# A change to a kernel

A Trainium2 kernel in raw Bass. Each change is traced through the code before it is run; then its result is given, and at the end why.

## The inputs

From the reference program:

~~~python
kernel_name = 'mk_xattn_ffn_d1_seqx_r8_c86f24'
~~~

The reference program's inputs, by name, type and shape:

~~~text
x: float32 [16, 128, 256]
ctx_1024: float32 [16, 128, 128]
fside_BxSx2_0: float32 [16, 128, 2]
L0_xattn_Wq: float32 [256, 256]
L0_xattn_Wkv: float32 [128, 512]
L0_xattn_Wout: float32 [256, 256]
L0_xattn_bout: float32 [256]
L0_ffn_gate_w: float32 [256, 8]
L0_ffn_gate_b: float32 [8]
L0_ffn_w1: float32 [8, 256, 1024]
L0_ffn_b1: float32 [8, 1024]
L0_ffn_w2: float32 [8, 1024, 256]
L0_ffn_b2: float32 [8, 256]
~~~

## The kernel

This version passes the check below. Parts that the changes do not touch are left out, as marked.

~~~python
from contextlib import ExitStack
import math
import numpy as np
import concourse.bass as bass
from concourse import mybir
F32 = mybir.dt.float32
F16 = mybir.dt.float16
I32 = mybir.dt.int32
ALU = mybir.AluOpType
ACT = mybir.ActivationFunctionType
AX = mybir.AxisListType
P = 128
B = 16
D = 256
DC = D // P
CD = 128
H = 32
HD = D // H
SLOT = 32
ROWT = P // SLOT
HG = H // ROWT
UNITS = 8
UH = H // UNITS
VW = SLOT
HALF = UNITS // 2
NPB = 2
E = 8
F = 1024
FC = F // P
EPS = 1e-5
QS = 64.0
XS = 64.0
WS = 256.0
MROW = 3 * HD
EXP_SCALE = 1.0 / (QS * QS * math.sqrt(HD))
# ... lines 36 to 41 stand in the diff
def rsqrt(eng, var, y, t, ti, done, base):
    n = [0]
    def chain(ins):
        n[0] += 1
        ins.then_inc(done, 1)
        eng.wait_ge(done, base + n[0])
    chain(eng.tensor_scalar(t[:, 0], var, EPS, None, ALU.add))
    chain(eng.tensor_copy(t[:, 1], t[:, 0].bitcast(I32)))
    chain(eng.tensor_scalar(ti, t[:, 1], -0.5, RSQRT_MAGIC, ALU.mult, ALU.add))
    guess = ti.bitcast(F32)
    for i in range(3):
        y_in = guess if i == 0 else y
        chain(eng.tensor_tensor(t[:, 1], y_in, y_in, ALU.mult))
        chain(eng.tensor_tensor(t[:, 2], t[:, 1], t[:, 0], ALU.mult))
        chain(eng.tensor_scalar(t[:, 2], t[:, 2], -0.5, 1.5, ALU.mult, ALU.add))
        chain(eng.tensor_tensor(y, y_in, t[:, 2], ALU.mult))
def build(nc, x, ctx_in, pos, wq, wkv, wout, bout, gate_w, gate_b, w1, b1, w2, b2, out):
    with ExitStack() as ctx:
        def sb(name, shape, dt):
            return ctx.enter_context(nc.sbuf_tensor(name, shape, dt))
        x1 = sb("x1", [P, B * D], F32)
        logits = sb("logits", [P, B, E], F32)
        w1h = sb("w1h", [P, E * DC * F], F16)
        w1l = sb("w1l", [P, E * DC * F], F16)
        w2h = sb("w2h", [P, E * FC * D], F16)
        w2l = sb("w2l", [P, E * FC * D], F16)
        ident = sb("ident", [P, P], F32)
        ident16 = sb("ident16", [P, P], F16)
        x2_dram = nc.dram_tensor("x2_dram", (B * P, 2 * D), F16, kind="Internal").ap()
        y_dram = nc.dram_tensor("y_dram", (2 * B * P + TILES * P, D), F32, kind="Internal").ap()
        attention(nc, x, ctx_in, pos, wq, wkv, wout, bout, gate_w, gate_b, w1, w2,
                  x1, logits, w1h, w1l, w2h, w2l, ident, ident16, x2_dram)
        experts(nc, b1, b2, out, x1, logits, w1h, w1l, w2h, w2l, ident, ident16, x2_dram, y_dram)
def attention(nc, x, ctx_in, pos, wq, wkv, wout, bout, gate_w, gate_b, w1, w2,
              x1, logits, w1h, w1l, w2h, w2l, ident, ident16, x2_dram):
    w1_chunks = w1.rearrange("e (k p) f -> (e k) p f", p=P)
    w2_chunks = w2.rearrange("e (h c p) d -> (e h) p c d", p=P, h=2)
    with ExitStack() as ctx:
        def sb(name, shape, dt):
            return ctx.enter_context(nc.sbuf_tensor(name, shape, dt))
# ... lines 82 to 85 left out
        wq_sb = sb("wq_sb", [P, DC, D], F32)
        wkv_sb = sb("wkv_sb", [P, 2 * D], F32)
        wout_sb = sb("wout_sb", [P, DC, D], F32)
        bout_bc = sb("bout_bc", [P, D], F32)
        gw_sb = sb("gw_sb", [P, DC, E], F32)
        gb_bc = sb("gb_bc", [P, E], F32)
        pos_sb = sb("pos_sb", [P, B, 2], F32)
        cos8 = sb("cos8", [P, B * HD], F32)
        sin8 = sb("sin8", [P, B * HD], F32)
        bn1 = sb("bn1", [P, 6], F32)
        mv1 = sb("mv1", [P, B * 2], F32)
        rs1 = sb("rs1", [P, B], F32)
        nt1 = sb("nt1", [P, 3, B], F32)
        nt1i = sb("nt1i", [P, B], I32)
        bn2 = sb("bn2", [P, 6], F32)
# ... lines 101 to 107 stand in the diff
        xT = sb("xT", [P, 3, P], F32)
        qk = sb("qk", [P, 2, D], F32)
        qkc = sb("qkc", [P, 2, D], F32)
        qks = sb("qks", [P, 2, D], F32)
        qx = [sb(f"qx{i}", [P, H, SLOT], F16) for i in range(2)]
        kx = sb("kx", [P, H, SLOT], F16)
        qT = [sb(f"qT{i}", [P, HG, P], F16) for i in range(2)]
        kT = [sb(f"kT{i}", [P, HG, P], F16) for i in range(2)]
# ... lines 116 to 120 left out
        attn = sb("attn", [P, D], F32)
        turned = sb("turned", [P, DC, P], F32)
        x1b = sb("x1b", [P, D], F32)
        x2f = sb("x2f", [P, D], F32)
        x2 = sb("x2", [P, 2, 2 * D], F16)
        w1_stage = sb("w1_stage", [P, F], F32)
        w2_stage = sb("w2_stage", [P, F], F32)
        ang, turns, turns_i, sincos = [o_sb[0][:, i * P:(i + 1) * P].rearrange("p (k n) -> p k n", k=2) for i in range(4)]
        turns_i = turns_i.bitcast(I32)
        s_bank = [bank(f"s_bank{i}", [P, 512], F32) for i in range(2)]
        t_bank = [bank(f"t_bank{i}", [P, 512], F32) for i in range(2)]
        o_bank = bank("o_bank", [P, HALF * P], F32)
# ... lines 133 to 155 stand in the diff
            return 8 * b + (16 if par == 0 else 8)
        def run_steps(eng, step):
            for s in range(-1, 2):
                step(s, s % 2)
            with eng.Fori(1, B // 2 - 1) as pair:
                step(2 * pair, 0)
# ... lines 162 to 164 left out
        def has(b):
            return not isinstance(b, int) or 0 <= b < B
        def peeled(s):
            return isinstance(s, int)
        block = ctx.enter_context(nc.Block())
        @block.sync
        def _(sp):
            sp.dma_start(pos_sb[:], pos.rearrange("b p c -> p b c")).then_inc(pos_loaded, 16)
            sp.dma_start(x1[:, :].rearrange("p (b d) -> p b d", b=B),
                         x.rearrange("b p d -> p b d")).then_inc(x_loaded, 16)
            sp.dma_start(wq_sb[:], wq.rearrange("(c p) n -> p c n", p=P)).then_inc(small_loaded, 16)
            sp.dma_start(wkv_sb[:], wkv).then_inc(small_loaded, 16)
            wout_heads = wout.rearrange("(a i j d) n -> a j i d n", a=2, i=UH, d=HD)
            for u in range(UNITS):
                sp.dma_start(wout_sb[(u % HALF) * SLOT:(u % HALF + 1) * SLOT, u // HALF, :],
                             wout_heads[u % 2, u // 2]).then_inc(small_loaded, 16)
            sp.dma_start(gw_sb[:], gate_w.rearrange("(c p) n -> p c n", p=P)).then_inc(small_loaded, 16)
            sp.dma_start(bout_bc[:], bout.rearrange("(a d) -> a d", a=1).to_broadcast([P, D])).then_inc(small_loaded, 16)
            sp.dma_start(gb_bc[:], gate_b.rearrange("(a d) -> a d", a=1).to_broadcast([P, E])).then_inc(small_loaded, 16)
            def step(s, par):
                if has(s + 2):
                    if not peeled(s) or s >= 0:
                        sp.wait_ge(pe_xT, count(s, 1))
                    sp.dma_start(ctx_sb[:, par, :], ctx_in[s + 2] if peeled(s) else ctx_in[bass.ds(s + 2, 1)].rearrange("a p c -> (a p) c")).then_inc(ctx_loaded[par], 16)
                if has(s + 1):
                    if has(s):
                        sp.wait_ge(act_w, count(s, 2))
                        sp.wait_ge(pool_w, count(s, 2))
                    c = s + 1
                    one = w1_chunks[c] if peeled(s) else w1_chunks[bass.ds(c, 1)].rearrange("a p f -> (a p) f")
                    two = w2_chunks[c] if peeled(s) else w2_chunks[bass.ds(c, 1)].rearrange("a p c d -> (a p) c d")
                    sp.dma_start(w1_stage[:], one).then_inc(w1_loaded, 16)
                    sp.dma_start(w2_stage[:].rearrange("p (c d) -> p c d", d=D), two).then_inc(w2_loaded, 16)
                b = s - 2
                if has(b):
                    sp.wait_ge(pool_x2lo, count(b, 1))
                    sp.dma_start(x2_dram[bass.ds(b * P, P), :], x2[:, par, :]).then_inc(x2_stored[par], 16)
            sp.dma_start(ctx_sb[:, 0, :], ctx_in[0]).then_inc(ctx_loaded[0], 16)
            run_steps(sp, step)
            for i in range(2):
                sp.wait_ge(x2_stored[i], 16 * (B // 2))
        @block.gpsimd
        def _(pool):
            pool.memset(ident[:], 0.0).then_inc(setup_p, 1)
            pool.wait_ge(setup_p, 1)
            pool.affine_select(out=ident[:], in_=ident[:], compare_op=ALU.not_equal, fill=1.0, base=0,
                               pattern=[[-1, P]], channel_multiplier=1).then_inc(setup_p, 1)
            pool.wait_ge(setup_p, 2)
            pool.tensor_copy(ident16[:], ident[:]).then_inc(consts_ready, 1)
            pool.memset(qx[0][:], 0.0)
            pool.memset(qx[1][:], 0.0)
# ... lines 216 to 219 left out
            pool.memset(kx[:, :, MROW], QS).then_inc(slots_ready, 1)
            def alone():
                pool.wait_ge(consts_ready, 1)
            def add_bias(b):
                pool.wait_ge(dve_xhat, count(b, 1))
                alone()
                xb = x1[:, bass.ds(b * D, D)]
                pool.tensor_tensor(xb, xb, bout_bc[:], ALU.add).then_inc(pool_xb, 1)
            def step(s, par):
                b = s + 1
                if has(b):
                    pool.wait_ge(act_qk, count(b, 1))
                    if peeled(b) and b == 0:
                        pool.wait_ge(tables_ready, 1)
                    if not peeled(b) or b >= 1:
                        pool.wait_ge(act_hi, count(b - 1, 1))
                    for i in range(2):
                        src = qk[:, i, :].rearrange("p (h d) -> p h d", d=HD)
                        for dst, table in ((qkc, cos8), (qks, sin8)):
                            tab = table[:, bass.ds(b * HD, HD)].rearrange("p (a d) -> p a d", a=1).to_broadcast([P, H, HD])
                            pool.tensor_tensor(dst[:, i, :].rearrange("p (h d) -> p h d", d=HD), src, tab,
                                               ALU.mult).then_inc(pool_mul, 1)
                    pool.wait_ge(pool_mul, count(b, 4))
                    pairs_c = qkc[:].rearrange("p i (n e) -> p (i n) e", e=2)
# ... lines 244 to 254 stand in the diff
                    q4 = qx[1 - par][:].rearrange("p h (k d) -> p h k d", d=HD)
                    k4 = kx[:].rearrange("p h (k d) -> p h k d", d=HD)
                    pool.tensor_tensor(q4[:, :, 2, :], qkc[:, 0, :].rearrange("p (h d) -> p h d", d=HD), q4[:, :, 0, :],
# ... lines 258 to 263 stand in the diff
                    pool.tensor_tensor(w1l[:, bass.ds(s * F, F)], w1_stage[:], w1h[:, bass.ds(s * F, F)],
                                       ALU.subtract).then_inc(pool_w, 1)
                    pool.wait_ge(act_w, count(s, 2))
                    alone()
                    pool.tensor_tensor(w2l[:, bass.ds(s * F, F)], w2_stage[:], w2h[:, bass.ds(s * F, F)],
                                       ALU.subtract).then_inc(pool_w, 1)
                if has(s + 2):
                    add_bias(s + 2)
            pool.wait_ge(small_loaded, 16 * (5 + UNITS))
# ... lines 273 to 275 left out
        def _(act):
            act.wait_ge(setup_v, 12)
            act.activation(sincos[:], ang[:], ACT.Sin).then_inc(setup_a, 1)
            def exp_unit(b, u):
                act.wait_ge(pe_st, count(b, UNITS, u + 1))
                if not peeled(b) or b * UNITS + u >= NPB:
                    act.wait_ge(pe_av, count(b, UNITS, u + 1 - NPB))
                act.activation(probs[u % NPB][:], t_bank[u % 2][:], ACT.Exp, scale=EXP_SCALE).then_inc(act_exp, 1)
            def split_weights(s, k):
                stage, hi, ready = ((w1_stage, w1h, 1), (w2_stage, w2h, 2))[k]
                act.wait_ge(dve_ws, count(s, 2, ready))
                act.copy(hi[:, bass.ds(s * F, F)], stage[:]).then_inc(act_w, 1)
            def step(s, par):
                b = s + 1
                def values(k):
                    act.wait_ge(pe_av, count(s - 1, UNITS, (k + 1) * HALF))
                    if not peeled(s - 1) or s - 1 >= 1:
                        act.wait_ge(pe_oT, count(s - 2, 2, k + 1))
                    act.copy(o_sb[k][:], o_bank[:]).then_inc(act_o, 1)
                for u in range(UNITS):
# ... lines 296 to 299 left out
                    if u == 0 and has(b):
                        act.wait_ge(pe_xT, count(b, 1))
                        if not peeled(b) or b >= 1:
                            act.wait_ge(pe_v, count(b - 1, 1))
                        act.copy(xT[:], m0[:, 0:3 * P].rearrange("p (c t) -> p c t", c=3)).then_inc(act_xT, 1)
                    if u == 0 and has(s - 2):
                        c = s - 2
                        act.wait_ge(pe_attnT, count(c, 1))
# ... lines 308 to 332 stand in the diff
                        if not peeled(b) or b >= 1:
                            act.wait_ge(pe_tk, count(b - 1, 1))
                        if not peeled(b) or b >= 2:
                            act.wait_ge(pe_tq2, count(b - 2, 1))
                        q4 = qx[1 - par][:].rearrange("p h (k d) -> p h k d", d=HD)
                        k4 = kx[:].rearrange("p h (k d) -> p h k d", d=HD)
                        qr = qkc[:, 0, :].rearrange("p (h a d) -> p h a d", a=1, d=HD).to_broadcast([P, H, 2, HD])
# ... lines 340 to 345 stand in the diff
                    act.wait_ge(pe_v, count(b, 1))
                    if not peeled(b) or b >= 2:
# ... lines 348 to 356 stand in the diff
            n = [0]
            def chain(ins):
                n[0] += 1
                ins.then_inc(setup_v, 1)
                dve.wait_ge(setup_v, n[0])
            dve.wait_ge(pos_loaded, 16)
# ... lines 363 to 366 left out
            chain(dve.tensor_scalar(ang[:, 1, :], ang[:, 0, :], math.pi / 2, None, ALU.add))
            chain(dve.tensor_scalar(turns_i[:], ang[:], 1.0 / TWO_PI, None, ALU.mult))
            chain(dve.tensor_copy(turns[:], turns_i[:]))
            chain(dve.scalar_tensor_tensor(ang[:], turns[:], -TWO_PI, ang[:], ALU.mult, ALU.add))
            for sign, cmp in ((-1.0, ALU.is_gt), (1.0, ALU.is_lt)):
                chain(dve.tensor_scalar(turns[:], ang[:], -sign * math.pi, sign * TWO_PI, cmp, ALU.mult))
                chain(dve.tensor_tensor(ang[:], ang[:], turns[:], ALU.add))
            chain(dve.tensor_scalar(ang[:], ang[:], math.pi, -math.pi, ALU.min, ALU.max))
            dve.wait_ge(x_loaded, 16)
            for b in range(B):
                chain(dve.bn_stats(bn1[:], x1[:, b * D:(b + 1) * D]))
# ... lines 378 to 380 left out
            rsqrt(dve, var1, rs1[:], nt1, nt1i[:], setup_v, base)
            n[0] = base + RSQRT_OPS
            dve.wait_ge(setup_a, 1)
            c2 = cos8[:].rearrange("p (n e) -> p n e", e=2)
            s2 = sin8[:].rearrange("p (n e) -> p n e", e=2)
            dve.tensor_scalar(c2[:, :, 0], sincos[:, 1, :], QS, None, ALU.mult)
            dve.tensor_scalar(c2[:, :, 1], sincos[:, 1, :], QS, None, ALU.mult)
            dve.tensor_scalar(s2[:, :, 0], sincos[:, 0, :], QS, None, ALU.mult)
            dve.tensor_scalar(s2[:, :, 1], sincos[:, 0, :], -QS, None, ALU.mult).then_inc(tables_ready, 1)
# ... lines 390 to 395 stand in the diff
            mx_units = mx[:].rearrange("p (k g j) -> p k g j", k=2, j=ROWT)
            def divide(b, k):
                oT = m2[:].rearrange("p (n c) -> p n c", c=VW)
                dve.wait_ge(pe_oT, count(b, 2, k + 1))
                dve.reciprocal(recip[:], oT[:, :, HD]).then_inc(dve_rec, 1)
                dve.wait_ge(dve_rec, count(b, 2, k + 1))
                if k == 0 and (not peeled(b) or b >= 1):
                    dve.wait_ge(pe_attnT, count(b - 1, 1))
                dve.tensor_tensor(attn[:, k * P:(k + 1) * P].rearrange("p (n d) -> p n d", d=HD), oT[:, :, 0:HD],
                                  recip[:].rearrange("p (n a) -> p n a", a=1).to_broadcast([P, HALF * UH, HD]),
                                  ALU.mult).then_inc(dve_norm, 1)
            def step(s, par):
                for u in range(UNITS):
                    if has(s):
                        dve.wait_ge(pe_s, count(s, UNITS, u + 1))
                        if u == 0 and (not peeled(s) or s >= 1):
                            dve.wait_ge(dve_m, count(s - 1, 1))
# ... lines 413 to 433 stand in the diff
                        dve.tensor_scalar(mv2[:, 0:1], st2[:, 0:1], 0.5, None, ALU.mult)
                        dve.scalar_tensor_tensor(st2[:, 3:4], st2[:, 2:3], 0.25, st2[:, 2:3], ALU.mult, ALU.mult).then_inc(dve_stats, 1)
                        dve.wait_ge(dve_stats, count(b, 3, 2))
                        dve.scalar_tensor_tensor(mv2[:, 1:2], st2[:, 1:2], 1.0 / D, st2[:, 3:4], ALU.mult, ALU.add).then_inc(dve_stats, 1)
# ... lines 438 to 470 stand in the diff
            run_steps(dve, step)
        @block.tensor
        def _(pe):
            pe.wait_ge(consts_ready, 1)
            pe.wait_ge(small_loaded, 16 * (5 + UNITS))
            def pack_T(dst, src, done):
                for g in range(HG):
                    last = pe.transpose(dst[:, g * P:(g + 1) * P],
                                        src[:, g * ROWT:(g + 1) * ROWT, :].rearrange("p h d -> p (h d)"), ident16[:])
                last.then_inc(done, 1)
            def av(b, par, u):
                pe.wait_ge(act_exp, count(b, UNITS, u + 1))
                if u == 0:
                    pe.wait_ge(act_v, count(b, 1))
                if u % HALF == 0:
                    k = u // HALF
                    if not peeled(b) or b >= 1 or k == 1:
                        pe.wait_ge(act_o, count(b, 2, k))
                for i in range(UH):
                    h = ((u % 2) * UH + i) * ROWT + u // 2
                    last = pe.matmul(o_bank[SLOT * i:SLOT * (i + 1), (u % HALF) * P:(u % HALF + 1) * P],
                                     v[par][:, h, :], probs[u % NPB][:, i * P:(i + 1) * P], start=True, stop=True)
                last.then_inc(pe_av, 1)
            def turn_values(b, k):
                pe.wait_ge(act_o, count(b, 2, k + 1))
                for n in range(HALF):
                    last = pe.transpose(m2[:, n * P:(n + 1) * P], o_sb[k][:, n * P:(n + 1) * P], ident[:])
                last.then_inc(pe_oT, 1)
            def scores(out_bank, stat, mov, rows, u, done):
                j = u // 2
                for i in range(UH):
                    g = (u % 2) * UH + i
# ... lines 503 to 517 stand in the diff
                            pe.wait_ge(dve_tq2, count(b, 1))
                        if not peeled(b) or b * UNITS + u >= 2:
                            pe.wait_ge(act_exp, count(b, UNITS, u - 1))
# ... lines 521 to 613 stand in the diff
    with ExitStack() as ctx:
        def sb(name, shape, dt):
            return ctx.enter_context(nc.sbuf_tensor(name, shape, dt))
        def bank(name, shape, dt):
            return ctx.enter_context(nc.psum_tensor(name, shape, dt))
        def sem(name):
# ... lines 620 to 624 left out
        iota_i = sb("iota_i", [P, P], I32)
        iota_f = sb("iota_f", [P, P], F32)
        mark_i = sb("mark_i", [P, B], I32)
        marks = sb("marks", [P, 2, B], F32)
        pad_i = sb("pad_i", [P, TILES], I32)
# ... lines 630 to 647 left out
        slot_i = sb("slot_i", [P, 2, B], I32)
        place_i = sb("place_i", [P, 2, B], I32)
        place = sb("place", [P, 2, B], F32)
        tile_of = sb("tile_of", [P, 2, B], F32)
        tile_hot = sb("tile_hot", [P, 2, B, TILES], F16)
# ... lines 653 to 685 left out
        sems = {n: sem("e_" + n) for n in names}
        (consts, ranks_in, loaded, shifted, exp_ready, routed, ranks_ready, tile_eq_ready, b1_ready,
         tile_hot_ready, place_hot_ready, marks_in, ids_ready, pe_b1, table_ready, pool_hot, pool_tokens, pool_rows,
         pe_x, pe_h, pe_y, dve_x, dve_hi, dve_lo, dve_y, act_h, combined, stored) = [sems[n] for n in names]
# ... lines 690 to 697 left out
        def run_tiles(eng, step, engine=None, table=None, most=0):
# ... lines 699 to 720 left out
        def _(sp):
            sp.dma_start(b1_rows[:], b1.rearrange("e (c p) -> (e c) p", p=P)).then_inc(loaded, 16)
            sp.dma_start(b2_bc[:], b2.rearrange("(a e) d -> a (e d)", a=1).to_broadcast([P, E * D])).then_inc(loaded, 16)
# ... lines 724 to 732 left out
        def _(pool):
# ... lines 734 to 749 left out
            def column(dst, ids, i, done):
                pool.wait_ge(consts, CONSTS)
                pool.tensor_copy(dst[:], ids[:, bass.ds(i, 1)]).then_inc(done, 1)
# ... lines 753 to 756 left out
            def step(i, par, _):
                if within(i + 3):
# ... lines 759 to 763 left out
                    pool.indirect_dma_start(out=xg[tp][:], out_offset=None, in_=x2_dram,
                                            in_offset=bass.IndirectOffsetOnAxis(ap=tile_tokens[tp][:], axis=0)).then_inc(x_gathered[tp], 16)
# ... lines 766 to 774 left out
        def _(act):
# ... lines 776 to 779 left out
            def step(i, par, at):
# ... lines 781 to 783 left out
                for k in range(2):
# ... lines 785 to 787 left out
                    for c in range(4):
                        f = 4 * k + c
                        last = act.activation(h[1 - par][:, f * P:(f + 1) * P], h_bank[2 * (1 - par) + k][:, c * P:(c + 1) * P],
                                              ACT.Gelu_apprx_tanh, bias=b1T[:, bass.ds(at[1] + f, 1)], scale=1.0 / (XS * WS))
                    last.then_inc(act_h, 1)
            run_tiles(act, step, mybir.EngineType.Activation, b1_at, (E - 1) * FC)
            for b in range(B):
                act.wait_ge(combined, b + 1)
                act.dma_start(out[b], x1[:, b * D:(b + 1) * D]).then_inc(stored, 16)
            act.wait_ge(stored, 16 * B)
        @block.vector
        def _(dve):
            n = [0]
            def chain(ins):
                n[0] += 1
                ins.then_inc(routed, 1)
                dve.wait_ge(routed, n[0])
            full = [P, B, E]
            chain(dve.tensor_reduce(top[:], logits[:], AX.X, ALU.max))
            dve.tensor_tensor(prob[:], logits[:], bc(top[:], full, 2), ALU.subtract).then_inc(shifted, 1)
# ... lines 808 to 822 left out
            dve.tensor_tensor(chosen[:], first[:], second[:], ALU.add).then_inc(ranks_in, 1)
# ... lines 824 to 891 left out
            dve.wait_ge(loaded, 32)
            dve.wait_ge(table_ready, 3)
            def step(i, par, at):
                def split(t, tp, k):
                    half = slice(k * 512, (k + 1) * 512)
                    dve.wait_ge(act_h, count(t, 2, k + 1))
                    if k == 0 and (not isinstance(t, int) or t >= 2):
                        dve.wait_ge(pe_y, t - 1)
                    dve.tensor_scalar(hh[tp][:, half], h[tp][:, half], XS, None, ALU.mult).then_inc(dve_hi, 1)
                    dve.wait_ge(dve_hi, count(t, 2, k + 1))
                    dve.scalar_tensor_tensor(hl[tp][:, half], h[tp][:, half], XS, hh[tp][:, half],
                                             ALU.mult, ALU.subtract).then_inc(dve_lo, 1)
# ... lines 904 to 913 left out
                if within(i):
# ... lines 915 to 917 left out
                    dve.scalar_tensor_tensor(y[par][:], y_bank[par][:, 0:D], 1.0 / (XS * WS), b2_bc[:, bass.ds(at[0], D)],
                                             ALU.mult, ALU.add).then_inc(dve_y, 1)
            run_tiles(dve, step, mybir.EngineType.DVE, b2_at, (E - 1) * D)
            for b in range(B):
                q, j = divmod(b, QB)
                xb = x1[:, b * D:(b + 1) * D]
# ... lines 924 to 926 left out
                dve.scalar_tensor_tensor(xb, yq[q % 2][:, 1, j], weight[1][:, b:b + 1], xb, ALU.mult, ALU.add).then_inc(combined, 1)
        @block.tensor
        def _(pe):
            pe.wait_ge(loaded, 32)
            pe.transpose(h_bank[0][:, 0:E * FC], b1_rows[:], ident[0:E * FC, 0:E * FC]).then_inc(pe_b1, 1)
# ... lines 932 to 936 left out
            for k in range(2):
                pe.wait_ge(tile_hot_ready, k + 1)
                for b in range(B):
                    pe.wait_ge(place_hot_ready, k * B + b + 1)
                    last = pe.matmul(y_bank[1][:, 0:TILES], place_hot[:, k, b, :], tile_hot[:, k, b, :],
                                     start=(k == 0 and b == 0), stop=(k == 1 and b == B - 1))
            last.then_inc(marks_in, 1)
# ... lines 944 to 946 left out
            def step(i, par, at):
# ... lines 948 to 950 left out
                for f in range(FC):
                    k, c = divmod(f, 4)
                    if within(t):
# ... lines 954 to 956 left out
                        for m, (w, x, d) in enumerate(terms):
                            last = pe.matmul(h_bank[2 * tp + k][:, c * P:(c + 1) * P],
                                             w[:, bass.ds(at[1] + (d * F + f * P), P)], xgT[tp][:, x + d, :],
                                             start=(m == 0), stop=(m == len(terms) - 1))
                        if c == 3:
                            last.then_inc(pe_h, 1)
                    if f == 3 and within(i + 2):
# ... lines 964 to 966 left out
                        for n in range(2 * DC):
                            last = pe.transpose(x_bank[:, n * P:(n + 1) * P], xg[par][:, n * P:(n + 1) * P], ident16[:])
                        last.then_inc(pe_x, 1)
                    if within(i):
# ... lines 971 to 974 left out
                        for m, (a, w) in enumerate(((hh, w2h), (hl, w2h), (hh, w2l))):
                            last = pe.matmul(y_bank[par][:, 0:D], a[par][:, f * P:(f + 1) * P],
                                             w[:, bass.ds(at[0] + f * D, D)],
                                             start=(f == 0 and m == 0), stop=(f == FC - 1 and m == 2))
                if within(i):
                    last.then_inc(pe_y, 1)
# ... lines 981 to 1002 left out
~~~

## The check

Each version is built for the chip and then run in the instruction-level simulator with its race detector on. The run must end, and the outputs must be finite and agree with the reference within bounds. A version can fail by a data race, a semaphore race, a deadlock, NaN or inf, wrong values, a read of memory that it has not written, or a refusal by the build. The simulator fills memory that was never written with NaN and refuses most reads of bytes that still belong to an earlier tile.

## Change 1, to the kernel above

~~~diff
--- before.py
+++ after.py
@@ -36,6 +36,7 @@
 TWO_PI = 2.0 * math.pi
 TILES = 2 * B + E - 1
 RSQRT_OPS = 15
+CHAIN2 = 11
 RSQRT_MAGIC = float(0x5F3759DF)
 def count(b, per, k=None):
     return b * per + (per if k is None else k)
@@ -101,7 +102,7 @@
         st2 = sb("st2", [P, 4], F32)
         mv2 = sb("mv2", [P, 2], F32)
         rs2 = sb("rs2", [P, 1], F32)
-        nt2 = sb("nt2", [P, 3, 1], F32)
+        nt2 = sb("nt2", [P, 3], F32)
         nt2i = sb("nt2i", [P, 1], I32)
         ctx_sb = sb("ctx_sb", [P, 2, CD], F32)
         xhat = sb("xhat", [P, D], F32)
@@ -133,23 +134,21 @@
         m0 = bank("m0", [P, 512], F32)
         m1 = bank("m1", [P, 512], F32)
         m2 = bank("m2", [P, 512], F32)
+        m0_16 = m0[:, :].bitcast(F16)
         m1_16 = m1[:, :].bitcast(F16)
-        m2_16 = m2[:, :].bitcast(F16)
         names = """consts_ready setup_v setup_a setup_p x_loaded pos_loaded small_loaded
         w1_loaded w2_loaded tables_ready slots_ready
         pe_xT pe_qk pe_v pe_tk pe_tq1 pe_tq2 pe_s pe_st pe_av pe_oT pe_attnT pe_out pe_x2T pe_gate
-        act_xT act_qk act_v act_hi act_exp act_o act_attnT act_x2hi act_x2T act_w
-        dve_ws dve_max dve_m dve_tk dve_tq1 dve_tq2 dve_rec dve_norm dve_x1 dve_bn dve_stats dve_gate
-        dve_xhat pool_xb pool_mul pool_rope pool_lo dve_chain dve_x2 pool_x2lo pool_w
-        stored""".split()
+        act_xT act_qk act_v act_tk act_x1 act_hi act_exp act_o act_attnT act_x2hi act_x2T act_w
+        dve_ws dve_max dve_m dve_tq1 dve_tq2 dve_rec dve_norm dve_x1 dve_bn dve_stats dve_gate
+        dve_xhat pool_xb pool_mul pool_rope pool_lo dve_chain dve_x2 pool_x2lo pool_w""".split()
         sems = {n: sem(n) for n in names}
         (consts_ready, setup_v, setup_a, setup_p, x_loaded, pos_loaded, small_loaded,
          w1_loaded, w2_loaded, tables_ready, slots_ready,
          pe_xT, pe_qk, pe_v, pe_tk, pe_tq1, pe_tq2, pe_s, pe_st, pe_av, pe_oT, pe_attnT, pe_out, pe_x2T, pe_gate,
-         act_xT, act_qk, act_v, act_hi, act_exp, act_o, act_attnT, act_x2hi, act_x2T, act_w,
-         dve_ws, dve_max, dve_m, dve_tk, dve_tq1, dve_tq2, dve_rec, dve_norm, dve_x1, dve_bn, dve_stats, dve_gate,
-         dve_xhat, pool_xb, pool_mul, pool_rope, pool_lo, dve_chain, dve_x2, pool_x2lo, pool_w,
-         stored) = [sems[n] for n in names]
+         act_xT, act_qk, act_v, act_tk, act_x1, act_hi, act_exp, act_o, act_attnT, act_x2hi, act_x2T, act_w,
+         dve_ws, dve_max, dve_m, dve_tq1, dve_tq2, dve_rec, dve_norm, dve_x1, dve_bn, dve_stats, dve_gate,
+         dve_xhat, pool_xb, pool_mul, pool_rope, pool_lo, dve_chain, dve_x2, pool_x2lo, pool_w) = [sems[n] for n in names]
         ctx_loaded = [sem(f"ctx_loaded{i}") for i in range(2)]
         x2_stored = [sem(f"x2_stored{i}") for i in range(2)]
         def paired(b, par):
@@ -244,11 +243,6 @@
                     pairs_s = qks[:].rearrange("p i (n e) -> p (i n) e", e=2)
                     pool.tensor_tensor(pairs_c[:, :, 0], pairs_c[:, :, 0], pairs_s[:, :, 1], ALU.add)
                     pool.tensor_tensor(pairs_c[:, :, 1], pairs_c[:, :, 1], pairs_s[:, :, 0], ALU.add).then_inc(pool_rope, 1)
-                b = s - 2
-                if has(b):
-                    pool.wait_ge(act_x2hi, count(b, 1))
-                    pool.tensor_tensor(x2[:, par, D:2 * D], x2f[:], x2[:, par, 0:D],
-                                       ALU.subtract).then_inc(pool_x2lo, 1)
                 b = s + 1
                 if has(b):
                     pool.wait_ge(act_hi, count(b, 1))
@@ -258,6 +252,11 @@
                                        ALU.subtract)
                     pool.tensor_tensor(k4[:, :, 1, :], qkc[:, 1, :].rearrange("p (h d) -> p h d", d=HD), k4[:, :, 0, :],
                                        ALU.subtract).then_inc(pool_lo, 1)
+                b = s - 2
+                if has(b):
+                    pool.wait_ge(act_x2hi, count(b, 1))
+                    pool.tensor_tensor(x2[:, par, D:2 * D], x2f[:], x2[:, par, 0:D],
+                                       ALU.subtract).then_inc(pool_x2lo, 1)
                 if has(s):
                     pool.wait_ge(act_w, count(s, 2, 1))
                     alone()
@@ -308,25 +307,16 @@
                         if not peeled(c) or c >= 1:
                             act.wait_ge(pe_gate, count(c - 1, 1))
                         act.copy(turned[:], m2[:, 0:D].rearrange("p (c t) -> p c t", c=DC)).then_inc(act_attnT, 1)
-                    if u == 1 and has(s):
-                        split_weights(s, 0)
-                    if u == 3 and has(b):
+                    if u == 1 and has(b):
                         act.wait_ge(pe_qk, count(b, 1))
                         if not peeled(b) or b >= 1:
                             act.wait_ge(pool_mul, count(b - 1, 4))
                         act.copy(qk[:], m1[:].rearrange("p (i d) -> p i d", i=2)).then_inc(act_qk, 1)
-                    if u == 5 and has(s - 2):
+                    if u == 3 and has(s - 2):
                         c = s - 2
-                        act.wait_ge(dve_x2, count(c, 1))
-                        if not peeled(c) or c >= 2:
-                            act.wait_ge(x2_stored[par], paired(c - 2, par))
-                        act.copy(x2[:, par, 0:D], x2f[:]).then_inc(act_x2hi, 1)
-                    if u == 6 and has(s - 2):
-                        c = s - 2
-                        act.wait_ge(pe_x2T, count(c, 1))
-                        act.wait_ge(pe_out, count(c, 1))
-                        act.mul(turned[:], m0[:, 0:D].rearrange("p (c t) -> p c t", c=DC), 1.0 / XS).then_inc(act_x2T, 1)
-                    if u == 6 and has(b):
+                        act.wait_ge(dve_x1, count(c, 1))
+                        act.copy(x1[:, bass.ds(c * D, D)], x1b[:]).then_inc(act_x1, 1)
+                    if u == 5 and has(b):
                         act.wait_ge(pool_rope, count(b, 1))
                         if peeled(b) and b == 0:
                             act.wait_ge(slots_ready, 1)
@@ -340,6 +330,19 @@
                         kr = qkc[:, 1, :].rearrange("p (h a d) -> p h a d", a=1, d=HD).to_broadcast([P, H, 2, HD])
                         act.copy(q4[:, :, 0:2, :], qr)
                         act.copy(k4[:, :, 0:4:2, :], kr).then_inc(act_hi, 1)
+                    if u == 5 and has(s - 2):
+                        c = s - 2
+                        act.wait_ge(dve_x2, count(c, 1))
+                        if not peeled(c) or c >= 2:
+                            act.wait_ge(x2_stored[par], paired(c - 2, par))
+                        act.copy(x2[:, par, 0:D], x2f[:]).then_inc(act_x2hi, 1)
+                    if u == 6 and has(s - 2):
+                        c = s - 2
+                        act.wait_ge(pe_x2T, count(c, 1))
+                        act.wait_ge(pe_out, count(c, 1))
+                        act.mul(turned[:], m0[:, 0:D].rearrange("p (c t) -> p c t", c=DC), 1.0 / XS).then_inc(act_x2T, 1)
+                    if u in (6, 7) and has(s):
+                        split_weights(s, u - 6)
                 if has(s - 1):
                     values(1)
                 if has(b):
@@ -348,9 +351,11 @@
                         act.wait_ge(pe_av, count(b - 2, UNITS))
                     if peeled(b) and b == 0:
                         act.wait_ge(slots_ready, 1)
-                    act.copy(v[1 - par][:, :, 0:HD], m0[:, 0:D].rearrange("p (h d) -> p h d", d=HD)).then_inc(act_v, 1)
-                if has(s):
-                    split_weights(s, 1)
+                    act.copy(v[1 - par][:, :, 0:HD], m1[:, 0:D].rearrange("p (h d) -> p h d", d=HD)).then_inc(act_v, 1)
+                    act.wait_ge(pe_tk, count(b, 1))
+                    if not peeled(b) or b >= 2:
+                        act.wait_ge(pe_st, count(b - 2, UNITS))
+                    act.copy(kT[1 - par][:], m1_16.rearrange("p (g t) -> p g t", g=HG)).then_inc(act_tk, 1)
             run_steps(act, step)
         @block.vector
         def _(dve):
@@ -390,6 +395,23 @@
             def normalize(b):
                 dve.tensor_scalar(xhat[:], x1[:, bass.ds(b * D, D)], mv1[:, bass.ds(b * 2, 1)], rs1[:, bass.ds(b, 1)],
                                   ALU.subtract, ALU.mult).then_inc(dve_xhat, 1)
+            def scaled_rsqrt(b):
+                steps = [0]
+                def chain(ins):
+                    steps[0] += 1
+                    ins.then_inc(dve_chain, 1)
+                    dve.wait_ge(dve_chain, count(b, CHAIN2, steps[0]))
+                var, a, p = nt2[:, 0:1], nt2[:, 1:2], nt2[:, 2:3]
+                chain(dve.tensor_scalar(var, mv2[:, 1:2], EPS, None, ALU.add))
+                chain(dve.tensor_copy(a, var.bitcast(I32)))
+                chain(dve.tensor_scalar(nt2i[:], a, -0.5, RSQRT_MAGIC, ALU.mult, ALU.add))
+                y = nt2i[:].bitcast(F32)
+                for last in (False, True):
+                    chain(dve.tensor_scalar(a, var, y, y, ALU.mult, ALU.mult))
+                    chain(dve.tensor_scalar(p, a, 3.0 / 8, -10.0 / 8, ALU.mult, ALU.add))
+                    chain(dve.tensor_scalar(p, p, a, 15.0 / 8, ALU.mult, ALU.add))
+                    chain(dve.tensor_scalar(rs2[:], p, y, XS if last else 1.0, ALU.mult, ALU.mult))
+                    y = rs2[:]
             def evacuate(dst, src, ready, done, b):
                 dve.wait_ge(ready, count(b, 1))
                 dve.tensor_copy(dst[:], src.rearrange("p (g t) -> p g t", g=HG)).then_inc(done, 1)
@@ -413,21 +435,16 @@
                         dve.tensor_reduce(mx_units[:, u % 2, :, u // 2],
                                           s_bank[u % 2][:].rearrange("p (h k) -> p h k", k=P),
                                           AX.X, ALU.max).then_inc(dve_max, 1)
-                    if u == 0 and has(s):
-                        for stage, loaded in ((w1_stage, w1_loaded), (w2_stage, w2_loaded)):
-                            dve.wait_ge(loaded, count(s, 16))
-                            dve.tensor_scalar(stage[:], stage[:], WS, None, ALU.mult).then_inc(dve_ws, 1)
                     if u == 2 and has(s - 2):
                         b = s - 2
-                        xb = x1[:, bass.ds(b * D, D)]
                         dve.wait_ge(pe_out, count(b, 1))
                         dve.wait_ge(pool_xb, count(b, 1))
-                        dve.tensor_tensor(xb, m1[:, 0:D], xb, ALU.add).then_inc(dve_x1, 1)
+                        if not peeled(b) or b >= 1:
+                            dve.wait_ge(act_x1, count(b - 1, 1))
+                        dve.tensor_tensor(x1b[:], m2[:, D:2 * D], x1[:, bass.ds(b * D, D)], ALU.add).then_inc(dve_x1, 1)
                         dve.wait_ge(dve_x1, count(b, 1))
-                        dve.tensor_scalar(x1b[:], xb, 1.0, None, ALU.mult).then_inc(dve_bn, 1)
-                        dve.wait_ge(dve_bn, count(b, 2, 1))
                         dve.bn_stats(bn2[:], x1b[:]).then_inc(dve_bn, 1)
-                        dve.wait_ge(dve_bn, count(b, 2))
+                        dve.wait_ge(dve_bn, count(b, 1))
                         dve.tensor_tensor(st2[:, 0:2], bn2[:, 1:3], bn2[:, 4:6], ALU.add)
                         dve.tensor_tensor(st2[:, 2:3], bn2[:, 1:2], bn2[:, 4:5], ALU.subtract).then_inc(dve_stats, 1)
                         dve.wait_ge(dve_stats, count(b, 3, 1))
@@ -438,33 +455,34 @@
                     if u == 3 and has(s - 2):
                         b = s - 2
                         dve.wait_ge(dve_stats, count(b, 3))
-                        rsqrt(dve, mv2[:, 1:2], rs2[:], nt2, nt2i[:], dve_chain, b * (RSQRT_OPS + 1))
-                        dve.tensor_scalar(nt2[:, 0], rs2[:], XS, None, ALU.mult).then_inc(dve_chain, 1)
-                        dve.wait_ge(dve_chain, count(b, RSQRT_OPS + 1))
+                        scaled_rsqrt(b)
                         if not peeled(b) or b >= 1:
                             dve.wait_ge(pe_x2T, count(b - 1, 1))
                             dve.wait_ge(pool_x2lo, count(b - 1, 1))
-                        dve.tensor_scalar(x2f[:], x1b[:], mv2[:, 0:1], nt2[:, 0],
+                        dve.tensor_scalar(x2f[:], x1b[:], mv2[:, 0:1], rs2[:],
                                           ALU.subtract, ALU.mult).then_inc(dve_x2, 1)
                     if u == 4 and has(s + 2):
                         dve.wait_ge(pe_xT, count(s + 1, 1))
                         normalize(s + 2)
-                    if u == 7 and has(s - 1):
-                        divide(s - 1, 0)
+                    if u in (5, 6) and has(s):
+                        stage, loaded = ((w1_stage, w1_loaded), (w2_stage, w2_loaded))[u - 5]
+                        dve.wait_ge(loaded, count(s, 16))
+                        dve.tensor_scalar(stage[:], stage[:], WS, None, ALU.mult).then_inc(dve_ws, 1)
                 if has(s):
                     dve.wait_ge(dve_max, count(s, UNITS))
                     dve.tensor_scalar(qx[par][:, :, MROW], mx[:], -1.0 / QS, None, ALU.mult).then_inc(dve_m, 1)
+                if has(s - 1):
+                    divide(s - 1, 0)
                 if has(s - 2):
                     b = s - 2
                     dve.wait_ge(pe_gate, count(b, 1))
-                    dve.tensor_tensor(logits[:, bass.ds(b, 1), :].rearrange("p a e -> p (a e)"), m1[:, 0:E], gb_bc[:], ALU.add).then_inc(dve_gate, 1)
+                    dve.tensor_tensor(logits[:, bass.ds(b, 1), :].rearrange("p a e -> p (a e)"), m0[:, D:D + E], gb_bc[:], ALU.add).then_inc(dve_gate, 1)
                 if has(s + 1):
                     if has(s - 1):
                         dve.wait_ge(pe_st, count(s - 1, UNITS))
-                    evacuate(qT[1 - par], m2_16, pe_tq1, dve_tq1, s + 1)
-                    evacuate(kT[1 - par], m1_16, pe_tk, dve_tk, s + 1)
+                    evacuate(qT[1 - par], m0_16, pe_tq1, dve_tq1, s + 1)
                 if has(s):
-                    evacuate(qT[par], m1_16, pe_tq2, dve_tq2, s)
+                    evacuate(qT[par], m0_16, pe_tq2, dve_tq2, s)
                 if has(s - 1):
                     divide(s - 1, 1)
             normalize(0)
@@ -503,15 +521,34 @@
                     last = pe.matmul(out_bank[:, i * P:(i + 1) * P], stat[SLOT * j:SLOT * j + rows, g, :],
                                      mov[SLOT * j:SLOT * j + rows, g, :], start=True, stop=True)
                 last.then_inc(done, 1)
+            def score_unit(s, par, u):
+                if u == 0:
+                    pe.wait_ge(dve_tq1, count(s, 1))
+                    pe.wait_ge(act_tk, count(s, 1))
+                if not peeled(s) or s * UNITS + u >= 2:
+                    pe.wait_ge(dve_max, count(s, UNITS, u - 1))
+                scores(s_bank[u % 2], qT[par], kT[par], MROW, u, pe_s)
             def step(s, par):
                 for u in range(UNITS):
-                    if has(s):
-                        if u == 0:
-                            pe.wait_ge(dve_tq1, count(s, 1))
-                            pe.wait_ge(dve_tk, count(s, 1))
-                        if not peeled(s) or s * UNITS + u >= 2:
-                            pe.wait_ge(dve_max, count(s, UNITS, u - 1))
-                        scores(s_bank[u % 2], qT[par], kT[par], MROW, u, pe_s)
+                    if u == 0 and has(s):
+                        score_unit(s, par, 0)
+                    if u == 0 and has(s - 2):
+                        b = s - 2
+                        pe.wait_ge(dve_norm, count(b, 2))
+                        for c in range(DC):
+                            last = pe.transpose(m2[:, c * P:(c + 1) * P], attn[:, c * P:(c + 1) * P], ident[:])
+                        last.then_inc(pe_attnT, 1)
+                    if u < UNITS - 1 and has(s):
+                        score_unit(s, par, u + 1)
+                    if u == 0 and has(s + 1):
+                        b = s + 1
+                        pe.wait_ge(dve_xhat, count(b, 1))
+                        pe.wait_ge(ctx_loaded[1 - par], paired(b, 1 - par))
+                        if has(s - 1):
+                            pe.wait_ge(dve_tq2, count(s - 1, 1))
+                        for c in range(DC):
+                            pe.transpose(m0[:, c * P:(c + 1) * P], xhat[:, c * P:(c + 1) * P], ident[:])
+                        pe.transpose(m0[:, DC * P:(DC + 1) * P], ctx_sb[:, 1 - par, :], ident[:]).then_inc(pe_xT, 1)
                     if has(s - 1):
                         b = s - 1
                         if u == 0:
@@ -521,93 +558,64 @@
                         scores(t_bank[u % 2], kT[1 - par], qT[1 - par], SLOT, u, pe_st)
                         if u >= 1:
                             av(b, 1 - par, u - 1)
-                    if u == 0 and has(s - 2):
-                        b = s - 2
-                        pe.wait_ge(dve_norm, count(b, 2))
-                        for c in range(DC):
-                            last = pe.transpose(m2[:, c * P:(c + 1) * P], attn[:, c * P:(c + 1) * P], ident[:])
-                        last.then_inc(pe_attnT, 1)
-                    if u == 0 and has(s + 1):
-                        b = s + 1
-                        pe.wait_ge(dve_xhat, count(b, 1))
-                        pe.wait_ge(ctx_loaded[1 - par], paired(b, 1 - par))
-                        if has(b - 1):
-                            pe.wait_ge(act_v, count(b - 1, 1))
-                        for c in range(DC):
-                            pe.transpose(m0[:, c * P:(c + 1) * P], xhat[:, c * P:(c + 1) * P], ident[:])
-                        pe.transpose(m0[:, DC * P:(DC + 1) * P], ctx_sb[:, 1 - par, :], ident[:]).then_inc(pe_xT, 1)
-                    if u == 1 and has(s - 2):
-                        b = s - 2
-                        pe.wait_ge(act_attnT, count(b, 1))
-                        if has(b + 1):
-                            pe.wait_ge(dve_tq2, count(b + 1, 1))
-                        else:
-                            pe.wait_ge(dve_gate, count(b - 1, 1))
-                        for c in range(DC):
-                            last = pe.matmul(m1[:, 0:D], turned[:, c, :], wout_sb[:, c, :], start=(c == 0), stop=(c == DC - 1))
-                        last.then_inc(pe_out, 1)
-                    if u == 3 and has(s + 1):
+                    if u == 1 and has(s + 1):
                         b = s + 1
                         pe.wait_ge(act_xT, count(b, 1))
-                        if has(s - 2):
-                            pe.wait_ge(dve_x1, count(s - 2, 1))
-                        elif has(s):
-                            pe.wait_ge(dve_tq2, count(s - 1, 1)) if has(s - 1) else pe.wait_ge(dve_tk, count(s, 1))
+                        if has(s):
+                            pe.wait_ge(act_tk, count(s, 1))
                         for c in range(DC):
                             pe.matmul(m1[:, 0:D], xT[:, c, :], wq_sb[:, c, :], start=(c == 0), stop=(c == DC - 1))
                         pe.matmul(m1[:, D:2 * D], xT[:, DC, :], wkv_sb[:, 0:D], start=True, stop=True).then_inc(pe_qk, 1)
-                    if u == 6 and has(s - 2):
+                    if u == 1 and has(s - 2):
+                        pe.wait_ge(act_attnT, count(s - 2, 1))
+                        for c in range(DC):
+                            last = pe.matmul(m2[:, D:2 * D], turned[:, c, :], wout_sb[:, c, :], start=(c == 0), stop=(c == DC - 1))
+                        last.then_inc(pe_out, 1)
+                    if u == 3 and has(s + 1):
+                        pe.wait_ge(act_qk, count(s + 1, 1))
+                        pe.matmul(m1[:, 0:D], xT[:, DC, :], wkv_sb[:, D:2 * D], start=True, stop=True).then_inc(pe_v, 1)
+                    if u == 5 and has(s - 2):
                         b = s - 2
                         pe.wait_ge(dve_x2, count(b, 1))
                         if has(s + 1):
                             pe.wait_ge(act_xT, count(s + 1, 1))
+                        elif has(s - 1):
+                            pe.wait_ge(dve_tq2, count(s - 1, 1))
+                        else:
+                            pe.wait_ge(dve_gate, count(b - 1, 1))
                         for c in range(DC):
                             last = pe.transpose(m0[:, c * P:(c + 1) * P], x2f[:, c * P:(c + 1) * P], ident[:])
                         last.then_inc(pe_x2T, 1)
                     if u == 6 and has(s - 1):
                         if has(s - 2):
                             pe.wait_ge(act_attnT, count(s - 2, 1))
-                        if has(s):
-                            pe.wait_ge(dve_tq1, count(s, 1))
+                            pe.wait_ge(dve_x1, count(s - 2, 1))
                         turn_values(s - 1, 0)
                     if u == 7 and has(s - 2):
-                        b = s - 2
-                        pe.wait_ge(act_x2T, count(b, 1))
-                        if has(s + 1):
-                            pe.wait_ge(act_qk, count(s + 1, 1))
+                        pe.wait_ge(act_x2T, count(s - 2, 1))
                         for c in range(DC):
-                            last = pe.matmul(m1[:, 0:E], turned[:, c, :], gw_sb[:, c, :], start=(c == 0), stop=(c == DC - 1))
+                            last = pe.matmul(m0[:, D:D + E], turned[:, c, :], gw_sb[:, c, :], start=(c == 0), stop=(c == DC - 1))
                         last.then_inc(pe_gate, 1)
-                    if u == 7 and has(s + 1):
-                        b = s + 1
-                        pe.wait_ge(act_xT, count(b, 1))
-                        if has(s - 2):
-                            pe.wait_ge(act_x2T, count(s - 2, 1))
-                        pe.matmul(m0[:, 0:D], xT[:, DC, :], wkv_sb[:, D:2 * D], start=True, stop=True).then_inc(pe_v, 1)
                 if has(s - 1):
                     av(s - 1, 1 - par, UNITS - 1)
                 if has(s + 1):
-                    b = s + 1
-                    pe.wait_ge(pool_lo, count(b, 1))
-                    if has(s - 1):
-                        pe.wait_ge(dve_norm, count(s - 1, 2, 1))
-                    pack_T(m2_16, qx[1 - par], pe_tq1)
-                    pe.wait_ge(act_qk, count(b, 1))
+                    pe.wait_ge(pool_lo, count(s + 1, 1))
                     if has(s - 2):
                         pe.wait_ge(dve_gate, count(s - 2, 1))
+                    else:
+                        pe.wait_ge(act_xT, count(s + 1, 1))
+                    pack_T(m0_16, qx[1 - par], pe_tq1)
+                    pe.wait_ge(act_v, count(s + 1, 1))
                     pack_T(m1_16, kx, pe_tk)
                 if has(s):
                     pe.wait_ge(dve_m, count(s, 1))
                     if has(s + 1):
-                        pe.wait_ge(dve_tk, count(s + 1, 1))
+                        pe.wait_ge(dve_tq1, count(s + 1, 1))
                     elif has(s - 2):
                         pe.wait_ge(dve_gate, count(s - 2, 1))
-                    pack_T(m1_16, qx[par], pe_tq2)
+                    pack_T(m0_16, qx[par], pe_tq2)
                 if has(s - 1):
-                    if has(s + 1):
-                        pe.wait_ge(dve_tq1, count(s + 1, 1))
-                    else:
-                        pe.wait_ge(dve_norm, count(s - 1, 2, 1))
+                    pe.wait_ge(dve_norm, count(s - 1, 2, 1))
                     turn_values(s - 1, 1)
             run_steps(pe, step)
 def experts(nc, b1, b2, out, x1, logits, w1h, w1l, w2h, w2l, ident, ident16, x2_dram, y_dram):
~~~

### Trace

Step 1. The diff, in order.
- Constants: `CHAIN2 = 11` added. `nt2` goes from `[P, 3, 1]` to `[P, 3]`.
- Views: `m0_16` replaces `m2_16`. Semaphores: `act_tk`, `act_x1` added; `dve_tk`, `stored` removed.
- Pool: the `x2lo` block moves behind `pool_lo`.
- ACT: `split_weights` moves to u 6 and 7, the qk copy to u 1, the hi copies to u 5 before `x2hi`. New `x1b`→`x1` copy at u 3. v is read from m1. New kT copy from m1_16.
- DVE: new `scaled_rsqrt`. x1b is written directly from m2[D:2D]. Weight scaling moves to u 5 and 6, `divide(.,0)` after `dve_m`. Gate is read from m0[D:D+E], both q evacuations from m0_16.
- PE: `score_unit` runs one unit ahead; out goes to m2[D:2D], v to m1, gate to m0, tq1 and tq2 to m0; waits rewritten.

Step 2. Names. String and tuple agree in order: `act_v act_tk act_x1 act_hi`, then `dve_m dve_tq1`. Every printed use of `dve_tk` and `m2_16` is replaced. Left-out lines cannot be checked for them.

Step 3. Does `scaled_rsqrt` count right? Three ops, then 2 × 4, give 11 = `CHAIN2`. For b=0 the waits are 1..11, for b=1 12..22. `RSQRT_OPS` stays 15 = 3 + 3·4 for rs1. The polynomial: a = var·y², p = (3a/8 − 10/8)·a + 15/8, y' = p·y, the third-order inverse-root step. With about 3.4% start error, a is off by about 7%, one step leaves about 1e-4, the second is below fp32 rounding. The last multiply carries XS, and `x2f` uses `rs2[:]` where it used nt2 with XS, so the scale is unchanged. Pointer scalars: `y, y` are both fp32 [P,1]; `a` goes with an immediate. The Trainium skill's VectorE page asks only that two pointer scalars share a dtype. Each op waits for its predecessor, so there is no stale scalar.

Step 4. Bank m0, middle step s. xT(s+1) at u 0 waits `dve_tq2, count(s - 1, 1)`, the last reader of m0 in step s-1. ACT reads it (`act_xT`). x2T at u 5 waits `act_xT, count(s + 1, 1)`. Gate at u 7 waits `act_x2T`. tq1 waits `dve_gate(s-2)`, tq2 waits `dve_tq1(s+1)`.
First steps: at s=-1 and s=0, 1 tq1 takes the else branch, `act_xT(s+1)`. At s=0 xT(1) overwrites tq1(0); `has(s-1)` is false, but score_unit 0 already waited `dve_tq1, count(0, 1)` earlier on PE. Closed.
Last steps: s=15, x2T(13) waits `dve_tq2(14)`; tq2(15) waits `dve_gate(13)`. s=16: x2T(14) waits `dve_tq2(15)`. s=17: `has(16)` is false, so it waits `dve_gate(14)`. Every reader is covered.

Step 5. Bank m1. qk(s+1) waits `act_tk(s)`; v at u 3 waits `act_qk(s+1)`; tk waits `act_v(s+1)`; ACT then reads tk. DVE no longer touches m1, so no ACT/DVE collision is left there.

Step 6. Bank m2. attnT(s-2) waits `dve_norm, count(b, 2)`, the last divide. out waits `act_attnT`, so ACT's read of the lower half is over before PE writes the upper half. turn_values(s-1,0) waits `act_attnT` and `dve_x1`, the latter covering DVE's read of m2[D:2D]. At s=1 there is no s-2 and m2 is unused. turn_values(s-1,1) waits `dve_norm, count(s - 1, 2, 1)`. The out group's two matmuls are adjacent, so the bank-wide clear by start hits no open group; gate and q are the same.

Step 7. Is x1b overwritten too early? ACT's copy reads x1b(b-1); DVE waits `act_x1, count(b - 1, 1)` before writing. ACT writes x1 only after `dve_x1`, behind DVE's read of x1 and its `pool_xb` wait. The bias add is therefore ordered before it. bn_stats waits `dve_x1`; `dve_bn` now rises once per b, and its wait is `count(b, 1)`. Good.

Step 8. kT and qT. ACT's kT[1-par] write for b=s+1 waits `pe_st, count(b - 2, UNITS)`: batch s-1, whose transposed scores in step s are the last readers of that buffer. Its ordinary scores came earlier on PE. DVE's qT[1-par] waits the same. qT[par] is replaced after `dve_max(s)` full, so scores(s) are over. The kT width is HG·P = 1024 fp16, one bank, which ScalarE may read.

Step 9. xT, turned, x2f, stages. xT is rewritten after `pe_v(b-1)`, now at u 3, the last reader. `turned`: attnT copy waits `pe_gate(c-1)`, x2T copy waits `pe_out(c)`. x2f waits `pe_x2T` and `pool_x2lo` of b-1; the latter implies `act_x2hi`. Stages: DVE waits `loaded`, ACT waits `dve_ws`, Pool waits `act_w`, SP waits both before reloading. ACT's hi copies to qx[1-par] wait `pe_tq2(b-2)`, to kx `pe_tk(b-1)`.

Step 10. Could the new order lock, in a middle step? PE u 0: unit 0, attnT, unit 1 (needs `dve_max(s-1)` full), xT, transposed scores. ACT u 0 then gets `pe_st`, `pe_xT`, `pe_attnT`. PE u 1: unit 2 needs max 0; qk needs `act_xT`; out needs `act_attnT`. DVE u 2 waits `pe_out`, which comes before unit 3 on PE; that needs only max 1. No loop. ACT u 3 waits `dve_x1`; PE u 3's v needs `act_qk` from ACT u 1. ACT u 5 waits `pool_rope`, fed by ACT u 1, then `dve_x2` from DVE u 3. DVE u 3 needs `pool_x2lo(s-3)`, posted in Pool's step s-1 after `act_x2hi(s-3)`, itself ACT's step s-1.

Step 11. The moved Pool block: Pool waits `act_hi` then `act_x2hi`, and ACT now issues hi then x2hi at u 5. Same order. PE u 5 x2T needs `dve_x2`; ACT u 6 needs `pe_x2T`; ACT's splits at u 6 and 7 need DVE u 5 and 6, which need units 5 and 6, issued by PE at u 4 and 5. The stage load needs only Pool's step s-1. PE u 7 gate needs ACT u 6 before the split.

Step 12. Step end. DVE: `dve_m`, then `divide(s-1,0)` needs PE u 6; gate needs PE u 7; tq1 evacuation, tq2 evacuation, divide 1. PE: av 7, tq1 (`pool_lo`, `dve_gate`), tk (`act_v`), tq2 (`dve_m`, `dve_tq1`), turn 1 (`dve_norm` first half). ACT: values(1), v, `pe_tk`, kT copy. PE waits `act_v` before tk and ACT waits `pe_tk` only after posting `act_v`. The exact place of `values(0)` is left out and unchanged; PE u 6 needs it, and the ACT waits added up to u 5 do not depend on PE u 6.

Step 13. Weighing. No fault was found. The riskiest new access is the m0 bank shared by xT, x2T, gate and both q transposes; it is closed by `pe.wait_ge(dve_gate, count(s - 2, 1))` and `pe.wait_ge(dve_tq2, count(s - 1, 1))`. The remaining risk lies in left-out lines. The forecast is a pass.

Verdict before the run: it passes the check (chance of passing: 88 in 100).

### Result

The version passed the check.

## Why change 1 passed

A near version failed with a data race:

~~~text
PsumBankConflict: PSUM bank conflict (core 0): Activation READ(m1) and the earlier DVE READ(m1) both use PSUM bank 6, partitions 0-31, and nothing orders them: the earlier instruction is DVE instruction #131 and engine Activation is only synchronized with DVE instructions through #126.
Prior Instruction I-1270 : DVE TensorTensor out=[dt.float32@logits_set:R[DVE_tmp_1275][[128, 128], [1, 8]]] in=[dt.float32@m1_set+256:[[512, 128], [1, 8]], dt.float32@gb_bc_set:[[8, 128], [1, 8]]] op=AluOpType.add  update:S[dve_gate]++1
[cut]
~~~

From that version to this one:

~~~diff
--- before.py
+++ after.py
@@ -477,5 +477,5 @@
                     b = s - 2
                     dve.wait_ge(pe_gate, count(b, 1))
-                    dve.tensor_tensor(logits[:, bass.ds(b, 1), :].rearrange("p a e -> p (a e)"), m1[:, D:D + E], gb_bc[:], ALU.add).then_inc(dve_gate, 1)
+                    dve.tensor_tensor(logits[:, bass.ds(b, 1), :].rearrange("p a e -> p (a e)"), m0[:, D:D + E], gb_bc[:], ALU.add).then_inc(dve_gate, 1)
                 if has(s + 1):
                     if has(s - 1):
@@ -582,4 +582,6 @@
                         elif has(s - 1):
                             pe.wait_ge(dve_tq2, count(s - 1, 1))
+                        else:
+                            pe.wait_ge(dve_gate, count(b - 1, 1))
                         for c in range(DC):
                             last = pe.transpose(m0[:, c * P:(c + 1) * P], x2f[:, c * P:(c + 1) * P], ident[:])
@@ -591,12 +593,7 @@
                         turn_values(s - 1, 0)
                     if u == 7 and has(s - 2):
-                        b = s - 2
-                        pe.wait_ge(act_x2T, count(b, 1))
-                        if has(s + 1):
-                            pe.wait_ge(act_qk, count(s + 1, 1))
-                        if not peeled(b) or b >= 1:
-                            pe.wait_ge(dve_gate, count(b - 1, 1))
+                        pe.wait_ge(act_x2T, count(s - 2, 1))
                         for c in range(DC):
-                            last = pe.matmul(m1[:, D:D + E], turned[:, c, :], gw_sb[:, c, :], start=(c == 0), stop=(c == DC - 1))
+                            last = pe.matmul(m0[:, D:D + E], turned[:, c, :], gw_sb[:, c, :], start=(c == 0), stop=(c == DC - 1))
                         last.then_inc(pe_gate, 1)
                 if has(s - 1):
@@ -605,11 +602,9 @@
                     pe.wait_ge(pool_lo, count(s + 1, 1))
                     if has(s - 2):
-                        pe.wait_ge(act_x2T, count(s - 2, 1))
+                        pe.wait_ge(dve_gate, count(s - 2, 1))
                     else:
                         pe.wait_ge(act_xT, count(s + 1, 1))
                     pack_T(m0_16, qx[1 - par], pe_tq1)
                     pe.wait_ge(act_v, count(s + 1, 1))
-                    if has(s - 2):
-                        pe.wait_ge(dve_gate, count(s - 2, 1))
                     pack_T(m1_16, kx, pe_tk)
                 if has(s):
@@ -618,5 +613,5 @@
                         pe.wait_ge(dve_tq1, count(s + 1, 1))
                     elif has(s - 2):
-                        pe.wait_ge(act_x2T, count(s - 2, 1))
+                        pe.wait_ge(dve_gate, count(s - 2, 1))
                     pack_T(m0_16, qx[par], pe_tq2)
                 if has(s - 1):
~~~

The gate logits were the weak point: a small product that DVE reads late in a step, in a bank ACT may be reading. This version puts them in `m0[:, D:D + E]`.

In m0, every ACT read is ordered against that DVE read:
- PE writes the gate only after `pe.wait_ge(act_x2T, count(s - 2, 1))`.
- The next x transpose follows the q transposes, which wait `dve_gate, count(s - 2, 1)`.
- In the tail, s=17 waits `dve_gate` for b=14 before x2T(15).

ACT's later m0 copies wait on `pe_xT` or `pe_x2T`, so they inherit these waits.

The near version kept the gate in `m1[:, D:D + E]`. The message names that DVE add, reading m1 at offset 256, against an ACT read of m1. The ACT instruction is cut. It is likely the v copy from `m1[:, 0:D]`, which waits on `pe_v`, issued at u 3 before the gate matmul. The kT copy was covered, because its transposes waited on `dve_gate`.

The columns are disjoint, yet the bank is the same. The message states the rule by bank and partitions, and the Trainium skill's PSUM page agrees, counting two reads as a collision. Here DVE has no printed access to m1.

On a chip. No chip run of this version is shown, and a pass in the simulator leaves that open.

The trace in hindsight. The forecast was right. Step 5 decided it with "DVE no longer touches m1"; step 4 supplied the other half, m0 for the middle steps and s=15 to 17, where s=17 waits for gate 14.

Step 11 is brief in "The stage load needs only Pool's step s-1": before loading chunk s, SP in its step s-1 also waits `act_w` for chunk s-1, and `pe_xT` where a context load is due. Pool's step s-1 itself waits for that `act_w`, and for `act_qk`, which follows that `pe_xT`, so the sentence holds and no loop follows.

The pass settles the lock question of steps 10 to 12 for the simulator, including the left-out place of `values(0)`, on which step 12 rested. Step 3's 3.4% start error was assumed; its result stands within the check's bounds.

To carry over. When a small PSUM product moves to another bank, list every ACT and DVE read of that whole bank, disjoint columns and read pairs included, and find the wait that orders each pair, in the last steps too.
